# First version of a hand-synchronised kernel for two conditioned residual layers, with split float32r matmuls and per-batch weight staging

A Trainium2 kernel in raw Bass, reviewed for correctness before it was run.

## The reference

~~~python
import numpy as np
import jax
import jax.numpy as jnp
def _softmax(x, axis=-1):
    return jax.nn.softmax(x, axis=axis)
def _gelu(x):
    return jax.nn.gelu(x, approximate=True)
def _silu(x):
    return jax.nn.silu(x)
def _sigmoid(x):
    return jax.nn.sigmoid(x)
def _layernorm(x, axis=-1, eps=1e-05):
    m = jnp.mean(x, axis=axis, keepdims=True)
    v = jnp.var(x, axis=axis, keepdims=True)
    return (x - m) / jnp.sqrt(v + eps)
def _scatter_add(tgt, idx, src, axis=0):
    return tgt.at[idx].add(src)
def _segment_sum(src, seg, n):
    return jax.ops.segment_sum(src, seg, n)
kernel_name = 'mk_cond_resid_d2_seqx_r2_cf0125'
def setup_inputs(seed: int=0):
    np.random.seed(seed)
    _w = jnp.asarray
    def _rec_inputs():
        import jax
        import jax.numpy as jnp
        _rk = jax.random.key(seed)
        x = -7.109e-05 + 0.9999 * jax.random.normal(jax.random.fold_in(_rk, 1), (128, 128, 1024), jnp.float32)
        _lenS = 128 - jax.random.randint(jax.random.fold_in(_rk, 7), (128,), 0, max(1, 128 // 4) + 1, jnp.int32)
        _lenS2 = 128 - jax.random.randint(jax.random.fold_in(_rk, 8), (128,), 0, max(1, 128 // 4) + 1, jnp.int32)
        itok_B_0_7 = jax.random.randint(jax.random.fold_in(_rk, 11), (128,), 0, 8, jnp.int32)
        itok_B_0_6 = jax.random.randint(jax.random.fold_in(_rk, 12), (128,), 0, 7, jnp.int32)
        return (x, itok_B_0_7, itok_B_0_6)
    x, itok_B_0_7, itok_B_0_6 = _rec_inputs()
    def _L0_cond_setup():
        import jax, jax.numpy as jnp
        import numpy as np
        B, C, D, T, N_SUBJECTS = (128, 128, 128, 1024, 8)
        key = jax.random.key(seed)
        kx, ks, kw = jax.random.split(key, 3)
        x = jax.random.normal(kx, (B, C, T), dtype=jnp.float32)
        subjects = jax.random.randint(ks, (B,), 0, N_SUBJECTS, dtype=jnp.int64)
        weights = jax.random.normal(kw, (N_SUBJECTS, C, D), dtype=jnp.float32) * (1.0 / C ** 0.5)
        return {'x': x, 'subjects': subjects, 'weights': weights}
    _L0_cond_all = _L0_cond_setup()
    _L0_cond_in = {k: v for k, v in _L0_cond_all.items() if k in ('weights',)}
    del _L0_cond_all
    def _L1_cond_setup():
        import jax, jax.numpy as jnp
        import numpy as np
        B, T, D_IN, D_OUT = (16, 1024, 1024, 1024)
        N_ADAPTERS, RANK = (8, 16)
        key = jax.random.key(seed)
        k_x, k_w, k_a, k_b, k_s, k_idx = jax.random.split(key, 6)
        x = jax.random.normal(k_x, (B, T, D_IN), dtype=jnp.float32)
        W = jax.random.normal(k_w, (D_OUT, D_IN), dtype=jnp.float32) * (1.0 / np.sqrt(D_IN))
        A = jax.random.normal(k_a, (N_ADAPTERS, RANK, D_IN), dtype=jnp.float32) * 0.02
        Bm = jax.random.normal(k_b, (N_ADAPTERS, D_OUT, RANK), dtype=jnp.float32) * 0.02
        scalings = jnp.ones((N_ADAPTERS,), dtype=jnp.float32)
        adapter_idx = jax.random.randint(k_idx, (B,), 0, N_ADAPTERS, dtype=jnp.int32)
        return {'x': x, 'W': W, 'A': A, 'Bm': Bm, 'scalings': scalings, 'adapter_idx': adapter_idx}
    _L1_cond_all = _L1_cond_setup()
    _L1_cond_in = {k: v for k, v in _L1_cond_all.items() if k in ('W', 'A', 'Bm', 'scalings')}
    del _L1_cond_all
    return {'x': x, 'itok_B_0_7': itok_B_0_7, 'itok_B_0_6': itok_B_0_6, 'L0_cond_weights': _L0_cond_in['weights'], 'L1_cond_W': _L1_cond_in['W'], 'L1_cond_A': _L1_cond_in['A'], 'L1_cond_Bm': _L1_cond_in['Bm'], 'L1_cond_scalings': _L1_cond_in['scalings']}
def reference(x, itok_B_0_7, itok_B_0_6, L0_cond_weights, L1_cond_W, L1_cond_A, L1_cond_Bm, L1_cond_scalings):
    import jax
    import jax.numpy as jnp
    def _L0_cond_ref(x, subjects, weights):
        import jax, jax.numpy as jnp
        import numpy as np
        B, C, D, T, N_SUBJECTS = (128, 128, 128, 1024, 8)
        w = weights[subjects]
        out = jnp.einsum('bct,bcd->bdt', x, w)
        return out
    def _L1_cond_ref(x, W, A, Bm, scalings, adapter_idx):
        import jax, jax.numpy as jnp
        import numpy as np
        B, T, D_IN, D_OUT = (16, 1024, 1024, 1024)
        N_ADAPTERS, RANK = (8, 16)
        H = jnp.einsum('btd,od->bto', x, W)
        A_b = A[adapter_idx]
        B_b = Bm[adapter_idx]
        s_b = scalings[adapter_idx]
        xa = jnp.einsum('btd,brd->btr', x, A_b)
        delta = jnp.einsum('btr,bor->bto', xa, B_b)
        delta = jax.lax.stop_gradient(delta * s_b[:, None, None])
        return H + delta
    x = x + _L0_cond_ref(x, itok_B_0_7, L0_cond_weights)
    x = x + _L1_cond_ref(x, L1_cond_W, L1_cond_A, L1_cond_Bm, L1_cond_scalings, itok_B_0_6)
    return x
_drawn_inputs = setup_inputs
def setup_inputs(seed=0):
    import zlib
    import numpy as np
    out = dict(_drawn_inputs(seed))
    spreads = {'L1_cond_scalings': (1.0, 0.2)}
    factors = {}
    for name, (base, spread) in spreads.items():
        noise = np.random.default_rng([zlib.crc32(name.encode()), seed]).standard_normal(out[name].shape)
        drawn = base * np.exp(spread * noise) if base else spread * noise
        out[name] = jnp.asarray(drawn.astype(out[name].dtype))
    for name, factor in factors.items():
        out[name] = (out[name] * factor).astype(out[name].dtype)
    return out
~~~

## The kernel

A first version; none has passed the check yet.

The kernel folds both residuals into the weights (`w + I` and `W^T + I`) and computes each batch as two chained matmuls plus a rank-16 adapter term. Every operand is split into a float32r high part and a float32r remainder, so that three fast products stand in for one fp32 product. GpSimd stages the subject and adapter tables that the ids select. The other engines run a software pipeline over 128 batches, four per trip, ordered by monotone semaphores. Preparation buffers share SBUF addresses with buffers that are needed later.

~~~python
from contextlib import ExitStack
import concourse.bass as bass
from concourse import mybir
P = 128
BANK = 512
UNROLL = 4
ALU = mybir.AluOpType
F32 = mybir.dt.float32
F32R = mybir.dt.float32r
I32 = mybir.dt.int32
def cond_resid_kernel(nc, x, subjects, adapters, w0, W, A, Bm, scalings, out):
    NB, C, T = x.shape
    NS, _, D = w0.shape
    O = W.shape[0]
    NA, RANK, _ = A.shape
    KT = T // P
    OT = O // P
    HALVES = O // BANK
    KPB = BANK // P
    YB = KT // KPB
    GROUPS = NB // UNROLL
    QUAD = 2 * RANK
    NQ = P // QUAD
    assert C == D == P and NA * RANK == P and QUAD == 32 and GROUPS >= 3
    with ExitStack() as ctx:
        def sb(name, shape, dt=F32, scope=ctx):
            return scope.enter_context(nc.sbuf_tensor(name, shape, dt))
        def psum(name, shape):
            return ctx.enter_context(nc.psum_tensor(name, shape, F32))
        def sem(name):
            return ctx.enter_context(nc.semaphore(name))
        m_hi = sb("m_hi", [P, KT, O], F32R)
        m_lo = sb("m_lo", [P, KT, O], F32R)
        atab = sb("atab", [P, NA, KT, QUAD], F32R)
        wtab = sb("wtab", [P, NS, 2, D], F32R)
        ident = sb("ident", [P, P])
        ids = sb("ids", [1, 2, NB], I32)
        scale = sb("scale", [P, 1])
        x_in = sb("x_in", [P, UNROLL, T])
        x_hi = sb("x_hi", [P, 2, T], F32R)
        x_lo = sb("x_lo", [P, 2, T], F32R)
        y_hi = sb("y_hi", [P, 2, KT, C], F32R)
        y_lo = sb("y_lo", [P, 2, KT, C], F32R)
        w_now = sb("w_now", [P, 2, 2, D], F32R)
        a_now = sb("a_now", [P, 2, KT, NQ, QUAD], F32R)
        stack = sb("stack", [P, C], F32R)
        with ExitStack() as prep:
            w_raw = sb("w_raw", [P, KT, OT, P], F32, prep)
        b_tab = sb("b_tab", [P, NA, O], F32R)
        with ExitStack() as prep:
            bt_hi = sb("bt_hi", [P, O], F32R, prep)
            bt_lo = sb("bt_lo", [P, O], F32R, prep)
            sel_hi = sb("sel_hi", [P, NA, NQ, 2, RANK], F32R, prep)
            sel_lo = sb("sel_lo", [P, NA, NQ, 2, RANK], F32R, prep)
        z_out = sb("z_out", [P, UNROLL, O])
        with ExitStack() as prep:
            a_raw = sb("a_raw", [P, T], F32, prep)
            w0_raw = sb("w0_raw", [P, NS, D], F32, prep)
        b_now = sb("b_now", [P, 2, O], F32R)
        b_raw = sb("b_raw", [P, NA, OT, RANK])
        b_flat = sb("b_flat", [P, OT, NA, RANK])
        z_ps = psum("z_ps", [P, 2, HALVES, BANK])
        y_ps = psum("y_ps", [P, YB, KPB, C])
        r_ps = psum("r_ps", [P, BANK])
        x_landed = [sem(f"x_landed{u}") for u in range(UNROLL)]
        w_landed = [sem(f"w_landed{k}") for k in range(KT)]
        small_landed = {n: sem(f"{n}_landed") for n in ("ids", "w0", "a", "b")}
        z_stored = [sem(f"z_stored{u}") for u in range(UNROLL)]
        ident_ready = sem("ident_ready")
        w0_biased = sem("w0_biased")
        wtab_hi = sem("wtab_hi")
        wtab_ready = sem("wtab_ready")
        at_turned = sem("at_turned")
        atab_hi = sem("atab_hi")
        atab_ready = sem("atab_ready")
        b_flat_ready = sem("b_flat_ready")
        bt_turned = sem("bt_turned")
        bt_scaled = sem("bt_scaled")
        bt_split = sem("bt_split")
        sel_zeroed = sem("sel_zeroed")
        sel_ready = sem("sel_ready")
        w_turned = sem("w_turned")
        m_biased = sem("m_biased")
        m_hi_ready = sem("m_hi_ready")
        m_ready = sem("m_ready")
        b_spread = sem("b_spread")
        btab_ready = [sem(f"btab_ready{h}") for h in range(HALVES)]
        x_hi_ready = sem("x_hi_ready")
        x_lo_ready = sem("x_lo_ready")
        w_staged = sem("w_staged")
        a_staged = sem("a_staged")
        b_staged = sem("b_staged")
        y_done = sem("y_done")
        y_hi_ready = sem("y_hi_ready")
        y_lo_ready = sem("y_lo_ready")
        r_done = sem("r_done")
        r_hi_ready = sem("r_hi_ready")
        stack_ready = sem("stack_ready")
        z_done = sem("z_done")
        z_copied = [sem(f"z_copied{h}") for h in range(HALVES)]
        MBANKS = KT * HALVES
        RING = 2 * HALVES
        def m_bank(n):
            return z_ps[:, (n % RING) // HALVES, n % HALVES, :]
        block = ctx.enter_context(nc.Block())
        @block.sync
        def _(sp):
            sp.dma_start(w0_raw[:, :, :], w0.rearrange("s c d -> c s d")).then_inc(small_landed["w0"], 16)
            sp.dma_start(x_in[:, 0, :], x[0]).then_inc(x_landed[0], 16)
            sp.dma_start(a_raw[:, :], A.rearrange("a r t -> (a r) t")).then_inc(small_landed["a"], 16)
            for k in range(KT):
                sp.dma_start(w_raw[:, k, :, :],
                             W[:, k * P:(k + 1) * P].rearrange("(n o) t -> o n t", o=P)).then_inc(w_landed[k], 16)
            for b in range(1, UNROLL):
                sp.dma_start(x_in[:, b, :], x[b]).then_inc(x_landed[b], 16)
            def step(g, u, last):
                if not last:
                    sp.wait_ge(x_hi_ready, UNROLL * g + u + 1)
                    sp.wait_ge(x_lo_ready, UNROLL * g + u + 1)
                    sp.dma_start(x_in[:, u, :], x[bass.ds(UNROLL * g + (UNROLL + u), 1), :, :].rearrange("b c t -> (b c) t"))\
                      .then_inc(x_landed[u], 16)
                for h in range(HALVES):
                    sp.wait_ge(z_copied[h], UNROLL * g + u + 1)
                sp.dma_start(out[bass.ds(UNROLL * g + u, 1), :, :].rearrange("b c t -> (b c) t"), z_out[:, u, :])\
                  .then_inc(z_stored[u], 16)
            with sp.Fori(0, GROUPS - 1) as g:
                for u in range(UNROLL):
                    step(g, u, False)
            for u in range(UNROLL):
                step(GROUPS - 1, u, True)
            for u in range(UNROLL):
                sp.wait_ge(z_stored[u], 16 * GROUPS)
        @block.gpsimd
        def _(pool):
            pool.dma_start(ids[0:1, 0, :], subjects.rearrange("(a b) -> a b", a=1)).then_inc(small_landed["ids"], 16)
            pool.dma_start(ids[0:1, 1, :], adapters.rearrange("(a b) -> a b", a=1)).then_inc(small_landed["ids"], 16)
            nc.gpsimd.memset(ident[:, :], 0.0).then_inc(ident_ready, 1)
            pool.wait_ge(ident_ready, 1)
            nc.gpsimd.affine_select(out=ident[:, :], in_=ident[:, :], compare_op=ALU.not_equal, fill=1.0,
                                    base=0, pattern=[[-1, P]], channel_multiplier=1).then_inc(ident_ready, 1)
            nc.gpsimd.memset(sel_hi[:, :, :, :, :].bitcast(F32), 0.0).then_inc(sel_zeroed, 1)
            nc.gpsimd.memset(sel_lo[:, :, :, :, :].bitcast(F32), 0.0).then_inc(sel_zeroed, 1)
            pool.wait_ge(ident_ready, 2)
            pool.wait_ge(sel_zeroed, 2)
            for q in range(NQ):
                sel = sel_hi if q % 2 == 0 else sel_lo
                for half in range(2):
                    nc.gpsimd.tensor_copy(sel[:, :, q, half, :],
                                          ident[:, :].rearrange("p (a r) -> p a r", r=RANK)).then_inc(sel_ready, 1)
            pool.wait_ge(small_landed["b"], 16 * (NA + 1))
            nc.gpsimd.tensor_copy(b_flat[:, :, :, :], b_raw[:, :, :, :].rearrange("p a n r -> p n a r"))\
              .then_inc(b_flat_ready, 1)
            pool.wait_ge(small_landed["ids"], 32)
            def stage(g, u, first):
                slot = u % 2
                again = not (first and u < 2)
                s = pool.value_load(ids[0:1, 0, bass.ds(UNROLL * g + u, 1)], min_val=0, max_val=NS - 1)
                a = pool.value_load(ids[0:1, 1, bass.ds(UNROLL * g + u, 1)], min_val=0, max_val=NA - 1)
                if first and u == 0:
                    pool.wait_ge(wtab_ready, 1)
                if again:
                    pool.wait_ge(y_done, YB * (UNROLL * g + u - 1))
                nc.gpsimd.tensor_copy(w_now[:, slot, :, :], wtab[:, bass.ds(s, 1), :, :].rearrange("p s h d -> p (s h) d"))\
                  .then_inc(w_staged, 1)
                if first and u == 0:
                    pool.wait_ge(atab_ready, YB)
                if again:
                    pool.wait_ge(r_done, UNROLL * g + u - 1)
                src = atab[:, bass.ds(a, 1), :, :]
                nc.gpsimd.tensor_copy(a_now[:, slot, :, :, :],
                                      src.rearrange("p a k r -> p (a k) r").unsqueeze(2).to_broadcast([P, KT, NQ, QUAD]))\
                  .then_inc(a_staged, 1)
                if first and u == 0:
                    for h in range(HALVES):
                        pool.wait_ge(btab_ready[h], NA)
                if again:
                    pool.wait_ge(z_done, HALVES * (UNROLL * g + u - 1))
                nc.gpsimd.tensor_copy(b_now[:, slot, :], b_tab[:, bass.ds(a, 1), :].rearrange("p a o -> p (a o)"))\
                  .then_inc(b_staged, 1)
            for u in range(UNROLL):
                stage(0, u, True)
            with pool.Fori(1, GROUPS) as g:
                for u in range(UNROLL):
                    stage(g, u, False)
        @block.scalar
        def _(act):
            act.dma_start(b_raw[:, :, :, :].rearrange("p a n r -> p a (n r)"),
                          Bm.rearrange("a (p n) r -> p a (n r)", n=OT)).then_inc(small_landed["b"], 16)
            for a in range(NA):
                act.dma_start(scale[a * RANK:(a + 1) * RANK, :],
                              scalings[a:a + 1].rearrange("(a b) -> a b", a=1).to_broadcast([RANK, 1]))\
                   .then_inc(small_landed["b"], 16)
            act.wait_ge(w0_biased, 1)
            nc.scalar.copy(wtab[:, :, 0, :], w0_raw[:, :, :]).then_inc(wtab_hi, 1)
            act.wait_ge(x_landed[0], 16)
            nc.scalar.copy(x_hi[:, 0, :], x_in[:, 0, :]).then_inc(x_hi_ready, 1)
            for n in range(YB):
                act.wait_ge(at_turned, n + 1)
                nc.scalar.copy(atab[:, :, n * KPB:(n + 1) * KPB, 0:RANK].rearrange("p a k r -> p k a r"),
                               y_ps[:, n, :, :].rearrange("p k (a r) -> p k a r", r=RANK)).then_inc(atab_hi, 1)
            for n in range(MBANKS):
                k, h = n // HALVES, n % HALVES
                if k // KPB == h:
                    act.wait_ge(m_biased, k + 1)
                else:
                    act.wait_ge(w_turned, n + 1)
                nc.scalar.copy(m_hi[:, k, h * BANK:(h + 1) * BANK], m_bank(n)).then_inc(m_hi_ready, 1)
            for n in range(0, NA * HALVES, 2):
                act.wait_ge(b_spread, n + 1)
                a, h = n // HALVES, n % HALVES
                nc.scalar.copy(b_tab[:, a, h * BANK:(h + 1) * BANK], m_bank(n)).then_inc(btab_ready[h], 1)
            def split_x(g, u):
                act.wait_ge(x_landed[u], 16 * g + 16)
                act.wait_ge(y_done, YB * (UNROLL * g + u - 1))
                nc.scalar.copy(x_hi[:, u % 2, :], x_in[:, u, :]).then_inc(x_hi_ready, 1)
            def split_y(g, u, first):
                if not (first and u < 2):
                    act.wait_ge(z_done, HALVES * (UNROLL * g + u - 1))
                for n in range(YB):
                    act.wait_ge(y_done, YB * (UNROLL * g + u) + n + 1)
                    nc.scalar.copy(y_hi[:, u % 2, n * KPB:(n + 1) * KPB, :], y_ps[:, n, :, :]).then_inc(y_hi_ready, 1)
            def split_r(g, u):
                act.wait_ge(r_done, UNROLL * g + u + 1)
                if not (isinstance(g, int) and g == 0 and u == 0):
                    act.wait_ge(z_done, HALVES * (UNROLL * g + u))
                nc.scalar.copy(stack[:, :], r_ps[:, 0:C]).then_inc(r_hi_ready, 1)
            def copy_z(g, u, first):
                act.wait_ge(z_done, HALVES * (UNROLL * g + u) + 1)
                if not first:
                    act.wait_ge(z_stored[u], 16 * g)
                nc.scalar.copy(z_out[:, u, 0:BANK], z_ps[:, u % 2, 0, :]).then_inc(z_copied[0], 1)
            act.wait_ge(x_landed[1], 16)
            nc.scalar.copy(x_hi[:, 1, :], x_in[:, 1, :]).then_inc(x_hi_ready, 1)
            split_y(0, 0, True)
            def step(g, u, first, last):
                split_r(g, u)
                if not (last and u == UNROLL - 1):
                    split_y(g + (u + 1) // UNROLL, (u + 1) % UNROLL, first and u + 1 < UNROLL)
                if not (last and u >= UNROLL - 2):
                    split_x(g + (u + 2) // UNROLL, (u + 2) % UNROLL)
                copy_z(g, u, first)
            for u in range(UNROLL):
                step(0, u, True, False)
            with act.Fori(1, GROUPS - 1) as g:
                for u in range(UNROLL):
                    step(g, u, False, False)
            for u in range(UNROLL):
                step(GROUPS - 1, u, False, True)
        @block.vector
        def _(dve):
            dve.wait_ge(small_landed["w0"], 16)
            dve.wait_ge(ident_ready, 2)
            nc.vector.tensor_tensor(w0_raw[:, :, :], w0_raw[:, :, :],
                                    ident[:, :].unsqueeze(1).to_broadcast([P, NS, D]), ALU.add).then_inc(w0_biased, 1)
            dve.wait_ge(wtab_hi, 1)
            nc.vector.tensor_tensor(wtab[:, :, 1, :], w0_raw[:, :, :], wtab[:, :, 0, :], ALU.subtract)\
              .then_inc(wtab_ready, 1)
            dve.wait_ge(x_hi_ready, 1)
            nc.vector.tensor_tensor(x_lo[:, 0, :], x_in[:, 0, :], x_hi[:, 0, :], ALU.subtract).then_inc(x_lo_ready, 1)
            for n in range(YB):
                dve.wait_ge(atab_hi, n + 1)
                tiles = slice(n * KPB, (n + 1) * KPB)
                nc.vector.tensor_tensor(atab[:, :, tiles, RANK:QUAD].rearrange("p a k r -> p k a r"),
                                        y_ps[:, n, :, :].rearrange("p k (a r) -> p k a r", r=RANK),
                                        atab[:, :, tiles, 0:RANK].rearrange("p a k r -> p k a r"), ALU.subtract)\
                  .then_inc(atab_ready, 1)
            dve.wait_ge(small_landed["b"], 16 * (NA + 1))
            for n in range(HALVES):
                dve.wait_ge(bt_turned, n + 1)
                bank = y_ps[:, n, :, :]
                hi, lo = [t[:, :].rearrange("p (c k) -> p k c", k=OT)[:, n * KPB:(n + 1) * KPB, :] for t in (bt_hi, bt_lo)]
                nc.vector.tensor_scalar(bank, bank, scale[:, 0:1], None, ALU.mult).then_inc(bt_scaled, 1)
                dve.wait_ge(bt_scaled, n + 1)
                nc.vector.tensor_copy(hi, bank).then_inc(bt_split, 1)
                dve.wait_ge(bt_split, 2 * n + 1)
                nc.vector.tensor_tensor(lo, bank, hi, ALU.subtract).then_inc(bt_split, 1)
            def bias_m(n):
                k, h = n // HALVES, n % HALVES
                if k // KPB == h:
                    dve.wait_ge(w_turned, n + 1)
                    tile = m_bank(n)[:, (k % KPB) * P:(k % KPB + 1) * P]
                    nc.vector.tensor_tensor(tile, tile, ident[:, :], ALU.add).then_inc(m_biased, 1)
            bias_m(0)
            for n in range(MBANKS):
                if n + 1 < MBANKS:
                    bias_m(n + 1)
                k, h = n // HALVES, n % HALVES
                cols = slice(h * BANK, (h + 1) * BANK)
                dve.wait_ge(m_hi_ready, n + 1)
                nc.vector.tensor_tensor(m_lo[:, k, cols], m_bank(n), m_hi[:, k, cols], ALU.subtract).then_inc(m_ready, 1)
            for n in range(1, NA * HALVES, 2):
                dve.wait_ge(b_spread, n + 1)
                a, h = n // HALVES, n % HALVES
                nc.vector.tensor_copy(b_tab[:, a, h * BANK:(h + 1) * BANK], m_bank(n)).then_inc(btab_ready[h], 1)
            def split_x(g, u):
                dve.wait_ge(x_hi_ready, UNROLL * g + u + 1)
                nc.vector.tensor_tensor(x_lo[:, u % 2, :], x_in[:, u, :], x_hi[:, u % 2, :], ALU.subtract)\
                  .then_inc(x_lo_ready, 1)
            def split_y(g, u):
                for n in range(YB):
                    dve.wait_ge(y_hi_ready, YB * (UNROLL * g + u) + n + 1)
                    tiles = slice(n * KPB, (n + 1) * KPB)
                    nc.vector.tensor_tensor(y_lo[:, u % 2, tiles, :], y_ps[:, n, :, :], y_hi[:, u % 2, tiles, :],
                                            ALU.subtract).then_inc(y_lo_ready, 1)
            def split_r(g, u):
                dve.wait_ge(r_hi_ready, UNROLL * g + u + 1)
                nc.vector.tensor_tensor(stack[P // 2:P, :], r_ps[P // 2:P, 0:C], stack[P // 2:P, :], ALU.subtract)\
                  .then_inc(stack_ready, 1)
            def copy_z(g, u, first):
                dve.wait_ge(z_done, HALVES * (UNROLL * g + u) + 2)
                if not first:
                    dve.wait_ge(z_stored[u], 16 * g)
                nc.vector.tensor_copy(z_out[:, u, BANK:2 * BANK], z_ps[:, u % 2, 1, :]).then_inc(z_copied[1], 1)
            split_x(0, 1)
            split_y(0, 0)
            def step(g, u, first, last):
                split_r(g, u)
                if not (last and u == UNROLL - 1):
                    split_y(g + (u + 1) // UNROLL, (u + 1) % UNROLL)
                if not (last and u >= UNROLL - 2):
                    split_x(g + (u + 2) // UNROLL, (u + 2) % UNROLL)
                copy_z(g, u, first)
            for u in range(UNROLL):
                step(0, u, True, False)
            with dve.Fori(1, GROUPS - 1) as g:
                for u in range(UNROLL):
                    step(g, u, False, False)
            for u in range(UNROLL):
                step(GROUPS - 1, u, False, True)
        @block.tensor
        def _(pe):
            mm = nc.tensor.matmul
            pe.wait_ge(small_landed["a"], 16)
            pe.wait_ge(ident_ready, 2)
            for k in range(KT):
                turned = nc.tensor.transpose(y_ps[:, k // KPB, k % KPB, :], a_raw[:, k * P:(k + 1) * P], ident[:, :])
                if k % KPB == KPB - 1:
                    turned.then_inc(at_turned, 1)
            pe.wait_ge(b_flat_ready, 1)
            for n in range(OT):
                if n % KPB == 0:
                    pe.wait_ge(atab_ready, n // KPB + 1)
                turned = nc.tensor.transpose(y_ps[:, n // KPB, n % KPB, :],
                                             b_flat[:, n, :, :].rearrange("p a r -> p (a r)"), ident[:, :])
                if n % KPB == KPB - 1:
                    turned.then_inc(bt_turned, 1)
            for n in range(MBANKS):
                k, h = n // HALVES, n % HALVES
                if h == 0:
                    pe.wait_ge(w_landed[k], 16)
                if n >= RING:
                    pe.wait_ge(m_ready, n - RING + 1)
                for j in range(KPB):
                    turned = nc.tensor.transpose(m_bank(n)[:, j * P:(j + 1) * P], w_raw[:, k, h * KPB + j, :], ident[:, :])
                turned.then_inc(w_turned, 1)
            def first_layer(g, u, again):
                slot = u % 2
                pe.wait_ge(w_staged, UNROLL * g + u + 1)
                pe.wait_ge(x_lo_ready, UNROLL * g + u + 1)
                for n in range(YB):
                    if again:
                        pe.wait_ge(y_lo_ready, YB * (UNROLL * g + u - 1) + n + 1)
                    for j in range(KPB):
                        k = n * KPB + j
                        cols = slice(k * P, (k + 1) * P)
                        yt = y_ps[:, n, j, :]
                        mm(yt, x_hi[:, slot, cols], w_now[:, slot, 0, :], start=True, stop=False)
                        mm(yt, x_hi[:, slot, cols], w_now[:, slot, 1, :], start=False, stop=False)
                        done = mm(yt, x_lo[:, slot, cols], w_now[:, slot, 0, :], start=False, stop=True)
                    done.then_inc(y_done, 1)
            def rank_part(g, u, again):
                slot = u % 2
                pe.wait_ge(a_staged, UNROLL * g + u + 1)
                pe.wait_ge(y_lo_ready, YB * (UNROLL * g + u) + YB)
                if again:
                    pe.wait_ge(stack_ready, UNROLL * g + u)
                for k in range(KT):
                    parts = a_now[:, slot, k, :, :].rearrange("p q r -> p (q r)")
                    mm(r_ps[:, 0:C], parts, y_hi[:, slot, k, :], start=(k == 0), stop=False)
                    done = mm(r_ps[:, 0:C], parts, y_lo[:, slot, k, :], start=False, stop=(k == KT - 1))
                done.then_inc(r_done, 1)
            def second_layer(g, u, first):
                slot = u % 2
                for h in range(HALVES):
                    if not (first and u < 2):
                        pe.wait_ge(z_copied[h], UNROLL * g + u - 1)
                    cols = slice(h * BANK, (h + 1) * BANK)
                    z = z_ps[:, slot, h, :]
                    for k in range(KT):
                        mm(z, y_hi[:, slot, k, :], m_hi[:, k, cols], start=(k == 0), stop=False)
                        mm(z, y_hi[:, slot, k, :], m_lo[:, k, cols], start=False, stop=False)
                        mm(z, y_lo[:, slot, k, :], m_hi[:, k, cols], start=False, stop=False)
                    if h == 0:
                        pe.wait_ge(stack_ready, UNROLL * g + u + 1)
                        pe.wait_ge(b_staged, UNROLL * g + u + 1)
                    mm(z, stack[:, :], b_now[:, slot, cols], start=False, stop=True).then_inc(z_done, 1)
            pe.wait_ge(m_ready, MBANKS)
            pe.wait_ge(bt_split, 2 * HALVES)
            pe.wait_ge(sel_ready, 2 * NQ)
            for n in range(NA * HALVES):
                a, h = n // HALVES, n % HALVES
                cols = slice(h * BANK, (h + 1) * BANK)
                if n >= RING:
                    pe.wait_ge(btab_ready[h], (n - RING) // HALVES + 1)
                mm(m_bank(n), sel_hi[:, a, :, :, :].rearrange("p q h r -> p (q h r)"), bt_hi[:, cols], start=True, stop=False)
                mm(m_bank(n), sel_lo[:, a, :, :, :].rearrange("p q h r -> p (q h r)"), bt_lo[:, cols], start=False, stop=True)\
                    .then_inc(b_spread, 1)
            for h in range(HALVES):
                pe.wait_ge(btab_ready[h], NA)
            first_layer(0, 0, False)
            def step(g, u, first, last):
                rank_part(g, u, not (first and u == 0))
                if not (last and u == UNROLL - 1):
                    first_layer(g + (u + 1) // UNROLL, (u + 1) % UNROLL, True)
                second_layer(g, u, first)
            for u in range(UNROLL):
                step(0, u, True, False)
            with pe.Fori(1, GROUPS - 1) as g:
                for u in range(UNROLL):
                    step(g, u, False, False)
            for u in range(UNROLL):
                step(GROUPS - 1, u, False, True)
INPUTS = ["x", "itok_B_0_7", "itok_B_0_6", "L0_cond_weights", "L1_cond_W", "L1_cond_A", "L1_cond_Bm",
          "L1_cond_scalings"]
def kernel(**inputs):
    import numpy as np
    import concourse.bacc as bacc
    from concourse.bass_utils import run_bass_kernel_spmd
    nc = bacc.Bacc("TRN2", target_bir_lowering=False, num_devices=1)
    arrays, args = {}, []
    for name in INPUTS:
        a = np.ascontiguousarray(inputs[name])
        arrays[f"in_{name}"] = a
        args.append(nc.dram_tensor(f"in_{name}", a.shape, mybir.dt.from_np(a.dtype), kind="ExternalInput").ap())
    shape = inputs["x"].shape
    args.append(nc.dram_tensor("out_0", shape, F32, kind="ExternalOutput").ap())
    cond_resid_kernel(nc, *args)
    r = run_bass_kernel_spmd(nc, [arrays], core_ids=[0])
    return r.results[0]["out_0"]
~~~

## The check

The check is the build for the chip, then a run in the instruction-level simulator with its race detector on. The run must end, and the outputs must be finite and agree with the reference within bounds. The ways it can end:

A. it passes
B. a data race: two accesses to the same memory (SBUF, PSUM or DRAM) that nothing orders, a PSUM bank conflict among them
C. a semaphore race: a wait that different increments can meet, or an increment or clear that is not ordered with a wait and can change what the wait sees
D. deadlock or hang: instructions wait on each other for ever, whether the build finds the cycle, the simulator stops, or the run times out
E. NaN or inf turns up in an output or on the way
F. wrong values: finite, but they differ from the reference by more than the check allows
G. a read of memory that was never written or still holds another tile's data, or an access out of bounds
H. the build refuses the kernel: no space, an operand or instruction that the hardware rules do not allow, or a check of the builder such as low-precision accumulation
I. the chip stops the program with an error

## The review, before the run

**Space.** The live SBUF tensors sum to about 208,930 bytes per partition. The Trainium skill's SBUF page leaves about 208 KiB (212,992), so they fit, though narrowly. PSUM uses 4 + 2 + 1 = 7 banks.

**Shared addresses.**
- `b_tab` lies on `w_raw`. Its writers wait on `b_spread`, which PE raises only after `pe.wait_ge(m_ready, MBANKS)`, and that follows every W transpose.
- `z_out` (16 KiB) lies on `bt_hi`, `bt_lo`, `sel_hi` and `sel_lo` (4 × 4 KiB). It is first written after `z_done`, behind `btab_ready[h] >= NA`.
- `b_now` lies on `a_raw` and `w0_raw`. Pool has passed `wtab_ready`, `atab_ready` and both `btab_ready` waits by then.

**Steady state, batch i = 4g+u.**
- `x_hi[slot]`: ACT waits `y_done >= 2(i-1)`, so `first_layer(i-2)` has ended. DVE's `x_lo` follows through `x_hi_ready`.
- `x_in[:, u]`: SP reloads after both `x_hi_ready` and `x_lo_ready` reach i+1. The last value needed is 16·31+16 = 512, from 32 loads.
- `y_ps` bank n: PE waits `y_lo_ready >= 2(i-1)+n+1`; ACT's read comes before DVE's.
- `y_hi[slot]`: ACT waits `z_done >= 2(i-1)`, so `second_layer(i-2)` has ended.
- `r_ps`: PE waits `stack_ready >= i`. `stack`: ACT waits `z_done >= 2i`.
- `z_ps[slot]`: PE waits `z_copied[h] >= i-1`. `z_out[u]`: both copiers wait `z_stored[u] >= 16g`.
- `w_now`, `a_now`, `b_now`: Pool waits for `y_done`, `r_done` and `z_done` of batch i-2.

**Deadlock.** PE runs rank(i), first(i+1), second(i). ACT and DVE run r(i), y(i+1), x(i+2), z(i).
- `first_layer(i+1)` needs x(i+1), which was split in step i-1, and `w_staged >= i+2`.
- Pool reaches that staging after b(i), which needs only `second_layer(i-2)`.
- SP's load of x(i+4) sits before its store of batch i, and the store waits only for z(i).
- The loops of PE, ACT and DVE cover 1..30 with groups 0 and 31 peeled; Pool covers 1..31 and SP 0..30. No cycle found.

**Preparation.**
- W transposes use a four-bank ring with `m_ready >= n-3`.
- `m_biased` rises once per k, on n = 2k + k//4, which matches ACT's `k + 1`.
- `btab_ready[0]` is raised only by ACT and `btab_ready[1]` only by DVE.
- In-place steps on one engine carry waits (`bt_scaled`, `bt_split`, `ident_ready`, `sel_zeroed`).

**Semaphores.** Loads sharing a count (`ids` 32, `b` 16·9 = 144) are awaited only at the full total. Each reused `x_landed[u]` or `z_stored[u]` has one DMA in flight.

**PSUM accumulation.** The Trainium skill's PSUM page says a starting matmul clears the written bits of the whole bank. In `first_layer` the four column groups of a bank run one after another, each finished before the next `start=True`. `r_ps` and each `z_ps` bank hold one group at a time. ACT and DVE never share a bank unordered.

**Layout.**
- `y_ps[t,k,d]` is the transposed first-layer result and feeds `second_layer` as lhsT.
- Bm uses o = 8p+n, undone by `"p (c k) -> p k c"`.
- Rank rows (q, h, r): `stack` holds the high part for q = 0,1 and the remainder for q = 2,3. `b_tab` alternates high and low by q, giving all four products, summed over A's high and low halves.
- Scalings are applied per (a r) row before the split.

**Uninitialised reads.** `sel_hi` and `sel_lo` are zeroed before the identity blocks are copied in. Only `r_ps[:, 0:C]` is read.

**Numerics.** The dropped low×low terms are negligible.

**Least trust.** Build legality. `nc.gpsimd.memset(sel_hi[:, :, :, :, :].bitcast(F32), 0.0)` writes, as plain fp32, bytes that a float32r matmul later reads: the odd q blocks of `sel_hi` and the even ones of `sel_lo`. A builder rule that every float32r operand come from a float32r write would refuse it. Zero is exact in either format, and every other operand is produced with an F32R output. The memset's four free dims are contiguous. The many register-valued waits are a smaller doubt.

Chances: A 0.60, B 0.06, C 0.02, D 0.05, E 0.01, F 0.05, G 0.03, H 0.17, I 0.01.

Forecast: A

## The result

The version passed the check.

## Why

No earlier try and no run with a part left out is shown. The pass says that the build accepted the kernel, the run ended without a reported race and the values agreed. Every consequence of a slip named below is not run.

**Input tiles.** SP reloads `x_in[:, u]` only after `sp.wait_ge(x_hi_ready, UNROLL * g + u + 1)` and the same wait on `x_lo_ready`, so both readers of the old batch have ended. Each `x_landed[u]` gets one early load and 31 in the loop, 512 in all, which is what the last `16 * g + 16` asks for at g = 31. Without the `x_lo_ready` wait, the load could overwrite bytes that the Vector engine is still subtracting from.

**Staged tables.** For batch i from 2 on, Pool waits for `y_done` at 2(i-1), `r_done` at i-1 and `z_done` at 2(i-1). These values mean that batch i-2, the last user of the slot, is finished. For `a_now` and `b_now`, one batch less would let the copy run under a matmul that still reads the slot. For `w_now`, from batch 3 on, the `z_done` wait of the staging before it already implies the `y_done` wait, because PE runs `first_layer(i-2)` before `second_layer(i-3)`.

**Output tiles.** Both copies into `z_out[:, u]` wait for `z_stored[u]` at `16 * g`, so the store from the previous trip has landed. SP stores only after both `z_copied` counts reach i+1.

**PSUM.** The W ring has four banks, and `pe.wait_ge(m_ready, n - RING + 1)` makes tile n wait for the reader of tile n-4. A value one lower would let PE write a bank that is still being read. On diagonal tiles ACT waits for `m_biased`, so the identity is in the bank before the high part is taken.

In `first_layer` the three products of one column group finish before the next `start=True`. The Trainium skill's PSUM page says that such a start clears the written bits of the whole bank in the quadrants written, but not the data. Finished groups therefore keep their sums. Had the groups been interleaved, a later start would have made an earlier group overwrite its partial sum.

**Waits with slack.** `first_layer(j)` waits for `y_lo_ready` up to 2j, but `rank_part(j-1)`, earlier on PE, has already waited for 2j. Likewise `stack_ready >= i` in `rank_part(i)` was already met in `second_layer(i-1)`. These places are safer than they look. Some `_done` waits are met early as well: on ACT, `split_y(i-1)` has waited for `y_done` up to 2i before `split_x(i)` asks for 2(i-1).

**Shared SBUF.** `b_tab` lies on `w_raw`, `z_out` on the B-table scratch, and `b_now` on `a_raw` and `w0_raw`. Each first write follows the last reader through one or more counts; `b_tab`, for example, waits for `b_spread`, which PE raises after all its reads of `w_raw`. The sharing saves 32 + 16 + 8 KiB. The tensors come to about 208,900 bytes of the roughly 212,800 available, so one more 4 KiB buffer would not fit.

**Ends of the loops.** The last group is peeled with `last` set, so no `x[128]` is loaded and no batch 128 is awaited.

**What stays open.** The build took `memset(sel_hi[...].bitcast(F32), 0.0)` before float32r matmuls. The pass does not show whether no rule covers such a write or the rule does not see through the bitcast. The margin of the float32r split against the bounds is not shown either.

## On a chip

No run on a chip is shown, so the chip's own float32r rounding and the real timing of engines and DMAs stay open. The same PSUM page says the chip does not guard the written bits and does not hold back a bank collision: colliding reads can return wrong data, colliding writes can be lost, and the run still goes to its end and then returns an error status. So there everything rests on the waits and start flags in the code.

## The review in hindsight

The forecast was right. What decided it was the batch-by-batch count in "Steady state, batch i = 4g+u": most of the reused buffers were paired with a wait and a number, and the totals given there and under "Semaphores" (512 from 32 loads, 32, 144) matched the increments. The cycle check and the three shared address ranges closed the other large risks.

The doubt it ranked highest was the build's view of `nc.gpsimd.memset(sel_hi[:, :, :, :, :].bitcast(F32), 0.0)`. The build accepted that line. Putting 0.17 on H was reasonable, because no printed line settles the rule.

One step is weak. "The dropped low×low terms are negligible" carries no estimate, although the identity is folded into both weights and the input itself passes through the split products. The pass agrees with the statement but does not replace the estimate.

The review also lists all waits alike. It does not notice that some, such as `stack_ready >= i` in `rank_part`, are already met by an earlier wait on PE, so they deserved less attention than the waits that nothing earlier implies.

## What to carry to other kernels

In a hand-synchronised pipeline, write down for each reused buffer its last reader on each engine, the count which that reader raises and the value that the next writer waits for, then check the first and last trips with numbers. Where scratch shares addresses with later buffers, find the wait or waits that prove every reader and writer of the scratch done. Where several accumulation groups share a PSUM bank, check that each group is finished before the next start, because a start clears the written bits of the whole bank in the quadrants it writes.
